# A change to a kernel

A Trainium2 kernel in raw Bass. Each change is traced through the code before it is run; then its result is given, and at the end why.

## The inputs

From the reference program:

~~~python
kernel_name = 'mk_prb_d2_jaxref_r8_79e052'
~~~

The reference program's inputs, by name, type and shape:

~~~text
L0_attn_x: float32 [2, 1024, 256]
L0_attn_A_log: float32 [256, 16]
L0_attn_D_param: float32 [256]
L0_attn_x_proj_w: float32 [160, 256]
L0_attn_dt_proj_w: float32 [256, 128]
L0_attn_dt_proj_b: float32 [256]
L0_ffn_router_w: float32 [8, 256]
L0_ffn_gate_w: float32 [8, 176, 256]
L0_ffn_up_w: float32 [8, 176, 256]
L0_ffn_down_w: float32 [8, 256, 176]
L1_attn_wq_sem: float32 [256, 1024]
L1_attn_wk_sem: float32 [256, 1024]
L1_attn_wq_geo: float32 [256, 1024]
L1_attn_wk_geo: float32 [256, 1024]
L1_attn_wv: float32 [256, 2048]
L1_attn_wo: float32 [2048, 256]
L1_attn_gate_logit: float32 [16]
L1_ffn_gate_w: float32 [60, 256]
L1_ffn_shared_gate_w: float32 [1, 256]
L1_ffn_w13: float32 [60, 352, 256]
L1_ffn_w2: float32 [60, 256, 176]
L1_ffn_se_gate_up_w: float32 [1408, 256]
L1_ffn_se_down_w: float32 [256, 704]
~~~

## The kernel

This version passes the check below. Parts that the changes do not touch are left out, as marked.

~~~python
from contextlib import ExitStack
import numpy as np
import concourse.bass as bass
from concourse import mybir
F32 = mybir.dt.float32
F32R = mybir.dt.float32r
BF16 = mybir.dt.bfloat16
I32 = mybir.dt.int32
U32 = mybir.dt.uint32
ALU = mybir.AluOpType
ACT = mybir.ActivationFunctionType
AX = mybir.AxisListType
P = 128
BATCH, SEQ, D = 2, 1024, 256
T = BATCH * SEQ
NT = T // P
DC = D // P
NG = 4
GT = NT // NG
# ... lines 20 to 26 left out
SHARED = 4
# ... lines 28 to 30 left out
RING = 4
GU_BANK, DN_BANK = (5, 3), (7, 2)
HEADS, QK = 16, 64
# ... lines 34 to 43 left out
def build(nc, x_in, a_log, d_param, xproj, dtproj, dt_bias, router0, w13_0, w2_0,
          router1, w13_1, w2_1, wqkv, wo_h, gate_logit, rope, out, only0=False):
    ctx = ExitStack()
    with ctx:
        def sb(name, shape, dt=F32):
            return ctx.enter_context(nc.sbuf_tensor(name, shape, dt))
        def sem(name):
            return ctx.enter_context(nc.semaphore(name))
        def dram(name, shape, dt=F32):
            return nc.dram_tensor(name, shape, dt).ap()
        ps = ctx.enter_context(nc.psum_tensor("ps", [P, 8, 512], F32))
# ... lines 55 to 61 left out
        xr = sb("xr", [P, NT, D])
# ... lines 63 to 65 left out
        before = sb("before", [P, P], BF16)
# ... lines 67 to 73 left out
        def sb0(name, shape, dt=F32):
            return base0.enter_context(nc.sbuf_tensor(name, shape, dt))
# ... lines 76 to 162 left out
        R0 = Route(TILES0, sorted0, result0, etab0, w13_0, w2_0, TILES0, E0)
        route_buffers(R0, 0, E0, 1, sb0, E0, sb0)
        ring_buffers(R0, 0, sb0)
        base0.close()
        def sbk(name, shape, dt=F32):
            return ctx1.enter_context(nc.sbuf_tensor(name, shape, dt))
# ... lines 169 to 174 stand in the diff
        negmax = sbk("negmax", [P, 2, 8])
        rw1 = sbk("rw1", [P, DC, E1 + 1])
        keep1 = {}
        def alloc_keep1(name, shape, dt=F32):
            return sbk(name, shape, dt)
        kslot = alloc_keep1
        att = ExitStack()
        def sba(name, shape, dt=F32):
            return att.enter_context(nc.sbuf_tensor(name, shape, dt))
        slot_w = kslot("slot1", [P, K1, NT], U32)
        weight_w = kslot("weight1", [P, NT, 8])
        ecoli_w = kslot("ecoli1", [P, 1], I32)
# ... lines 187 to 204 stand in the diff
        over = ExitStack()
# ... lines 206 to 216 stand in the diff
        over2.close()
        att.close()
        over3 = ExitStack()
        ring_buffers(R1, 1, lambda n, sh, dt=F32: over3.enter_context(nc.sbuf_tensor(n, sh, dt)))
        over3.close()
        ctx1.close()
# ... lines 223 to 253 left out
        s_par1 = sem("params1_loaded")
# ... lines 255 to 259 left out
        s_wraw = sem("head_weights_loaded")
        s_wsc = sem("head_weights_scaled")
        s_ws = sem("head_weights_split")
        s_wor = sem("wo_loaded")
        s_wos = sem("wo_split")
        s_rnd = sem("weights_rounded")
        s_S = sem("scores_ready")
        s_max = sem("max_ready")
        s_exp = sem("exp_ready")
        s_T = sem("probs_transposed")
        s_pr = sem("probs_rounded")
        s_pl = sem("probs_split")
        s_b6 = sem("bank6_filled")
        s_a6 = sem("bank6_rounded")
        s_e6 = sem("bank6_taken")
        s_b7 = sem("bank7_filled")
        s_a7 = sem("bank7_rounded")
        s_e7 = sem("bank7_taken")
        s_t2 = sem("rotated")
        s_rot = sem("rotation_added")
        s_qr = sem("qk_rounded")
        s_ql = sem("qk_split")
        s_rinv = sem("sums_inverted")
# ... lines 283 to 285 left out
        def w(eng, s, value):
            if not isinstance(value, int) or value > 0:
                eng.wait_ge(s, value)
        def route_dve(v, r):
# ... lines 290 to 319 left out
            v.tensor_tensor(r.cumx[:], r.cum[:], r.m[:], ALU.subtract).then_inc(r.m_ready, 1)
# ... lines 321 to 327 left out
            half = r.E // 2
# ... lines 329 to 342 left out
        def route_pe(pe, r):
            pe.wait_ge(r.m_ready, 1)
            half = r.E // 2
# ... lines 346 to 366 left out
        def zero_fill(sp, r):
# ... lines 368 to 370 left out
            for q in range(r.zero_dmas):
                n = min(rows, total - q * rows)
                sp.dma_start(r.slots[q * rows:q * rows + n, :].rearrange("(p a) d -> p (a d)", p=P),
                             zeros[:, 0:n * D // P]).then_inc(r.zeroed, 16)
        def tile_steps(eng, r, fn):
            first_shared, end = r.routed // RING, r.tiles_n // RING
# ... lines 377 to 394 left out
        def experts_sp(sp, r):
            def fn(i, q, kind):
                s = i * RING + q
                if kind(0):
# ... lines 399 to 401 left out
                    if kind(0) == 'routed':
                        sp.dma_start(r.xs[:, q], r.slots[bass.ds(s * P, P), :]).then_inc(r.x_loaded[q], 16)
                        sp.dma_start(r.w13[:, q], r.w13_dram[bass.ds(e, 1)].rearrange("o p c n -> (o p) c n")).then_inc(r.w13_loaded[q], 16)
                    else:
                        token_tile = i - r.routed // RING
                        sp.dma_start(r.xs[:, q], xn[:, bass.ds(token_tile, 1), :].rearrange("p o d -> p (o d)")).then_inc(r.x_loaded[q], 16)
# ... lines 408 to 410 left out
        def experts_pool(g, r):
            def load(i, q):
# ... lines 413 to 415 left out
                g.dma_start(r.w2[:, q], r.w2_dram[bass.ds(e, 1)].rearrange("o p c n -> (o p) c n")).then_inc(r.w2_loaded[q], 16)
# ... lines 417 to 426 left out
        def experts_pe(pe, r):
            uses = r.routed // RING
            def fn(i, q, kind):
# ... lines 430 to 454 left out
                if kind(3):
# ... lines 456 to 458 left out
                    if kind(3) == 'routed':
                        pe.wait_ge(r.w2_loaded[b], (turn + 1) * 16)
                        w(pe, r.y_copied, s - 4)
                        bank, begins, ends = DN_BANK[b % 2], True, True
                    else:
# ... lines 464 to 470 left out
                        bank, begins, ends = DN_BANK[0], b == 0, b == SHARED - 1
# ... lines 472 to 476 left out
        def experts_act(act, r):
            def fn(i, q, kind):
                s = i * RING + q
                if kind(0):
                    act.wait_ge(r.xt_ready, s + 1)
                    w(act, r.gu_ready, s - 1)
                    act.copy(r.xt[:, q % 2], ps[:, 4, 0:D]).then_inc(r.xt_copied, 1)
# ... lines 484 to 488 left out
                if kind(3) == 'routed':
# ... lines 490 to 492 left out
                    act.copy(r.yy[:, b], ps[:, DN_BANK[b % 2], 0:D]).then_inc(r.y_copied, 1)
                if kind(4) == 'routed':
                    b = (q - 4) % RING
                    act.wait_ge(r.y_copied, s - 3)
                    act.dma_start(r.result[bass.ds((s - 4) * P, P), :], r.yy[:, b]).then_inc(r.stored[b], 16)
            tile_steps(act, r, fn)
        def experts_dve(v, r):
            def add_result(i, k):
# ... lines 501 to 505 left out
                xi = xr[:, bass.ds(i, 1), :].rearrange("p o d -> p (o d)")
                v.scalar_tensor_tensor(xi, r.got[:, k, :], r.weight[:, bass.ds(i, 1), k], xi, ALU.mult, ALU.add).then_inc(r.added, 1)
            def fn(i, q, kind):
                s = i * RING + q
                if kind(1):
                    b = (q - 1) % 2
                    v.wait_ge(r.tanh_ready, s)
                    v.scalar_tensor_tensor(r.ga[:, b], r.th[:, b], 1.0, ps[:, GU_BANK[b], 0:INNER], ALU.add, ALU.mult).then_inc(r.act_step, 1)
                    v.wait_ge(r.act_step, s)
                    w(v, r.ht_ready, s - 2)
                    v.scalar_tensor_tensor(r.hh[:, b], r.ga[:, b], 0.5, ps[:, GU_BANK[b], INNER:2 * INNER], ALU.mult, ALU.mult).then_inc(r.h_done, 1)
# ... lines 517 to 521 left out
                if kind(3) == 'shared' and q == 2:
                    token_tile = i - 1 - r.routed // RING
                    v.wait_ge(r.dn_done, s - 2)
                    xi = xr[:, bass.ds(token_tile, 1), :].rearrange("p o d -> p (o d)")
                    v.scalar_tensor_tensor(xi, ps[:, DN_BANK[0], 0:D], r.weight[:, bass.ds(token_tile, 1), r.K], xi,
                                           ALU.mult, ALU.add).then_inc(r.shared_added, 1)
                if r.tiles_n > r.routed and (not isinstance(i, int) and kind(0) == 'shared' or isinstance(i, int) and i >= r.tiles_n // RING):
                    add_result(i - 2 - r.routed // RING, q)
            tile_steps(v, r, fn)
        def gather_pool(g, r):
# ... lines 532 to 534 left out
            for i in range(NT):
                for k in range(r.K):
                    if n >= 4:
                        g.wait_ge(r.added, n - 3)
                    g.indirect_dma_start(r.got[:, n % 4, :], None, r.result[:, :],
                                         bass.IndirectOffsetOnAxis(ap=r.slot[:, k, i:i + 1], axis=0)).then_inc(r.gathered[n % 4], 16)
                    n += 1
        def gather_dve(v, r):
            n = 0
            for i in range(NT):
                for k in range(r.K):
                    v.wait_ge(r.gathered[n % 4], 16 * (n // 4 + 1))
                    if k > 0:
                        v.wait_ge(r.added, n)
                    v.scalar_tensor_tensor(xr[:, i, :], r.got[:, n % 4, :], r.weight[:, i, k:k + 1], xr[:, i, :],
# ... lines 550 to 567 stand in the diff
            with eng.Fori(1, HEADS - 1) as h:
                for b in range(BATCH):
# ... lines 570 to 844 stand in the diff
                sp.wait_ge(s_wos, h)
                sp.dma_start(woraw[:], wo_h[bass.ds(h, 1)].rearrange("o p n -> (o p) n")).then_inc(s_wor, 16)
        block = ctx.enter_context(nc.Block())
        @block.sync
        def _(sp):
            for g in range(NG):
                sp.dma_start(xr[:, g * GT:(g + 1) * GT, :],
# ... lines 852 to 866 left out
            for b in range(BATCH):
                with sp.Fori(0, STATES // 2) as j:
                    for q in range(2):
                        it = b * STATES + j * 2 + q
                        sp.wait_ge(s_hc, it + 1)
                        for rows, off in ((brow, 0), (crow, STATES)):
                            sp.dma_start(rows[:, q, :], bc_rows[bass.ds(j * 2 + q + off, 1), b * SEQ:(b + 1) * SEQ]
                                         .to_broadcast([P, SEQ])).then_inc(s_row[q], 16)
            experts_sp(sp, R0)
            if not only0:
                sp.wait_ge(s_xn, 2 * NG)
                sp.dma_start(rw1[:], router1).then_inc(s_par1, 16)
                sp.dma_start(rope_t[:], rope).then_inc(s_par1, 16)
                sp.dma_start(gsc[:, 0, :], gate_logit.to_broadcast([P, HEADS])).then_inc(s_par1, 16)
# ... lines 881 to 888 stand in the diff
                    sp.wait_ge(R1.added, (q + 1) * GT * K1)
                    sp.dma_start(out[q * GT * P:(q + 1) * GT * P, :].rearrange("(i p) d -> p i d", p=P),
                                 xr[:, q * GT:(q + 1) * GT, :]).then_inc(s_out, 16)
                sp.wait_ge(s_out, 16 * NG)
                for q in range(RING):
                    sp.wait_ge(R1.stored[q], 16 * R1.routed // RING)
                sp.wait_ge(R1.zeroed, 16 * R1.zero_dmas)
            if only0:
                sp.wait_ge(R0.added, NT)
                sp.dma_start(out.rearrange("(i p) d -> p i d", p=P), xr[:]).then_inc(s_out, 16)
# ... lines 899 to 903 left out
        def _(g):
# ... lines 905 to 932 left out
                g.tensor_tensor(stat[:, 3, q * GT:(q + 1) * GT], stat[:, 2, q * GT:(q + 1) * GT],
                                neg_half[:, q * GT:(q + 1) * GT], ALU.pow).then_inc(s_rstd, 1)
            g.wait_ge(s_xn, 2 * NG)
            g.affine_select(out=maskb[:], in_=zero_b[:], compare_op=ALU.is_ge, fill=-1e9, base=0,
                            pattern=[[-1, P]], channel_multiplier=1).then_inc(s_mask, 1)
            g.wait_ge(s_mask, 1)
# ... lines 939 to 946 stand in the diff
        @block.vector
        def _(v):
            def ln(first):
                for q in range(NG):
                    sl = slice(q * GT, (q + 1) * GT)
                    st = first + 5 * q
# ... lines 953 to 955 left out
                    if first == 0:
# ... lines 957 to 959 left out
                    step(v.tensor_reduce(stat[:, 0, sl], xr[:, sl, :], AX.X, ALU.add), 1)
                    step(v.tensor_scalar(stat[:, 1, sl], stat[:, 0, sl], -1.0 / D, None, ALU.mult), 2)
                    step(v.tensor_tensor(xn[:, sl, :], xr[:, sl, :], stat[:, 1, sl].unsqueeze(2).to_broadcast([P, GT, D]), ALU.add), 3)
                    s3 = (sw[:].rearrange("p a n -> p (a n)") if first else sq[:, 0:GT * D]).rearrange("p (i d) -> p i d", d=D)
                    step(v.tensor_tensor(s3, xn[:, sl, :], xn[:, sl, :], ALU.mult), 4)
                    step(v.tensor_reduce(stat[:, 0, sl], s3, AX.X, ALU.add), 5)
                    v.tensor_scalar(stat[:, 2, sl], stat[:, 0, sl], 1.0 / D, EPS, ALU.mult, ALU.add).then_inc(s_var, 1)
                    v.wait_ge(s_rstd, first // (5 * NG) * NG + q + 1)
                    v.tensor_tensor(xn[:, sl, :], xn[:, sl, :], stat[:, 3, sl].unsqueeze(2).to_broadcast([P, GT, D]), ALU.mult)\
# ... lines 969 to 978 left out
            v.tensor_tensor(R0.weight[:, :, 0], R0.top[:, :, 1], R0.top[:, :, 0], ALU.subtract).then_inc(s_spa, 1)
            v.wait_ge(s_spa, 2)
            v.tensor_scalar(R0.weight[:, :, 0], R0.weight[:, :, 1], 1.0, None, ALU.add).then_inc(s_spa, 1)
            v.wait_ge(s_spa, 3)
            v.reciprocal(R0.weight[:, :, 0], R0.weight[:, :, 0]).then_inc(s_spa, 1)
            v.wait_ge(s_spa, 4)
            for b in range(BATCH):
# ... lines 986 to 990 left out
                dl = delta[:, :, b * SEQ:(b + 1) * SEQ]
# ... lines 992 to 994 left out
                sstep(v.tensor_scalar(sp_z, sp_e, 2.0, None, ALU.add))
                sstep(v.reciprocal(sp_z, sp_z))
                sstep(v.tensor_tensor(sp_s, sp_e, sp_z, ALU.mult))
                sstep(v.tensor_tensor(sp_z, sp_s, sp_s, ALU.mult))
# ... lines 999 to 1004 left out
                v.tensor_tensor(dx[:, :, b * SEQ:(b + 1) * SEQ], dl, xnT[:, :, b * SEQ:(b + 1) * SEQ], ALU.mult).then_inc(s_delta, 1)
# ... lines 1006 to 1009 left out
            for b in range(BATCH):
                with v.Fori(0, STATES // 2) as j:
                    for q in range(2):
# ... lines 1013 to 1016 left out
                        v.tensor_tensor(state[:, q], dx[:, :, b * SEQ:(b + 1) * SEQ],
                                        brow[:, q, :].unsqueeze(1).to_broadcast([P, DC, SEQ]), ALU.mult).then_inc(s_dbx, 1)
                        v.wait_ge(s_dbx, it + 1)
                        v.wait_ge(s_dec, it + 1)
                        v.tensor_tensor_scan(flat, decay[:, q].rearrange("p c t -> p (c t)"), flat, 0.0,
                                             ALU.mult, ALU.add).then_inc(s_scan, 1)
                        v.wait_ge(s_scan, it + 1)
                        v.tensor_tensor(state[:, q], state[:, q],
                                        crow[:, q, :].unsqueeze(1).to_broadcast([P, DC, SEQ]), ALU.mult).then_inc(s_hc, 1)
                v.wait_ge(s_ysum, 2 + (b + 1) * STATES)
                v.wait_ge(s_dec, (b + 1) * STATES)
                for c in range(DC):
                    last = v.scalar_tensor_tensor(delta[:, c, b * SEQ:(b + 1) * SEQ], xnT[:, c, b * SEQ:(b + 1) * SEQ],
                                                  dpar[:, c:c + 1], ps[:, 2 * c:2 * c + 2, :].rearrange("p a t -> p (a t)"), ALU.mult, ALU.add)
                last.then_inc(s_yT, 1)
            for i in range(NT // 2):
                v.wait_ge(s_yT_ps, i + 1)
                v.tensor_tensor(xr[:, 2 * i:2 * i + 2, :], xr[:, 2 * i:2 * i + 2, :],
                                ps[:, i % 2, :].rearrange("p (a d) -> p a d", a=2), ALU.add).then_inc(s_yadd, 1)
# ... lines 1036 to 1042 left out
            for q in range(NG):
                sl = slice(q * 512, (q + 1) * 512)
                v.wait_ge(s_xnT1, q + 1)
                v.tensor_copy(xnr[:, :, sl], xnT1[:, :, sl]).then_inc(s_split, 1)
                v.wait_ge(s_split, 2 * q + 1)
                v.tensor_tensor(xnl[:, :, sl], xnT1[:, :, sl], xnr[:, :, sl].bitcast(F32), ALU.subtract).then_inc(s_split, 1)
# ... lines 1049 to 1054 left out
            gstep(v.tensor_scalar(gsc[:], gsc[:], 1.0, None, ALU.add))
            gstep(v.reciprocal(gsc[:], gsc[:]))
            gstep(v.tensor_scalar(gsc[:, 1, :], gsc[:, 1, :], -1.0, 1.0, ALU.mult, ALU.add))
            gstep(v.tensor_scalar(gsc[:], gsc[:], QK ** -0.5, None, ALU.mult))
# ... lines 1059 to 1062 left out
            v.tensor_tensor(soft, R1.logit[:, :, 0:E1], top0.to_broadcast([P, NT, E1]), ALU.subtract).then_inc(s_w1, 1)
            v.tensor_tensor(R1.weight[:, :, 0:K1], R1.top[:, :, 0:K1], top0.to_broadcast([P, NT, K1]), ALU.subtract).then_inc(s_w1, 1)
            v.memset(R1.weight[:, :, K1:], 0.0).then_inc(s_w1, 1)
            v.wait_ge(s_w1a, 3)
            v.tensor_reduce(R1.weight[:, :, 5], soft, AX.X, ALU.add).then_inc(s_w1, 1)
            v.tensor_scalar(R1.weight[:, :, K1], R1.weight[:, :, K1], 1.0, None, ALU.add).then_inc(s_w1, 1)
            v.wait_ge(s_w1, 5)
            v.reciprocal(R1.weight[:, :, K1:6], R1.weight[:, :, K1:6]).then_inc(s_w1, 1)
            v.wait_ge(s_w1, 6)
# ... lines 1072 to 1079 stand in the diff
            act.wait_ge(s_par, 96)
            act.activation(alog[:], alog[:], ACT.Exp).then_inc(s_aneg, 1)
            act.wait_ge(s_aneg, 1)
            act.mul(aneg[:], alog[:], -1.0).then_inc(s_aneg, 1)
            for q in range(4):
                act.wait_ge(s_xd, 2 * q + 1)
                act.copy(dtT[:, q * 512:(q + 1) * 512], ps[:, (2 * q) % 4, :]).then_inc(s_xdc, 1)
                act.wait_ge(s_xd, 2 * q + 2)
                act.copy(bcT[:, q * 512:(q + 1) * 512], ps[0:2 * STATES, (2 * q + 1) % 4, :]).then_inc(s_xdc, 1)
            act.wait_ge(s_spa, 1)
            act.activation(R0.weight[:, :, 1], R0.weight[:, :, 0], ACT.Exp).then_inc(s_spa, 1)
            for b in range(BATCH):
                if b:
                    act.wait_ge(s_sp, 10)
                for c in range(DC):
                    for q in range(2):
                        m = b * 4 + c * 2 + q
                        act.wait_ge(s_dp, m + 1)
                        act.activation(sp_x[:, c * SEQ + q * 512:c * SEQ + (q + 1) * 512], ps[:, m % 4, :], ACT.Identity,
# ... lines 1099 to 1106 left out
            for b in range(BATCH):
                with act.Fori(0, STATES // 2) as j:
                    for q in range(2):
                        it = b * STATES + j * 2 + q
                        act.wait_ge(s_hc, it + 1)
                        for c in range(DC):
                            last = act.activation(decay[:, q, c, 1:SEQ], delta[:, c, b * SEQ + 1:(b + 1) * SEQ], ACT.Exp,
                                                  scale=aneg[:, c, bass.ds(j * 2 + q, 1)])
# ... lines 1115 to 1118 left out
            for q in range(NG):
                act.wait_ge(s_xnT1_ps, q + 1)
                for c in range(DC):
                    last = act.copy(xnT1[:, c, q * 512:(q + 1) * 512], ps[:, (q % 2) * 2 + c, :])
                last.then_inc(s_xnT1, 1)
            act.wait_ge(s_par1, 64)
            act.activation(gsc[:], gsc[:], ACT.Exp, scale=-1.0).then_inc(s_gact, 1)
# ... lines 1126 to 1132 left out
        def _(pe):
# ... lines 1134 to 1208 left out
            pe.wait_ge(s_par1, 64)
# ... lines 1210 to 1217 left out
def layouts(v):
# ... lines 1219 to 1233 left out
    wv = heads(v['L1_attn_wv'], P)
    half = QK // 2
# ... lines 1236 to 1262 left out
~~~

## The check

Each version is built for the chip and then run in the instruction-level simulator with its race detector on. The run must end, and the outputs must be finite and agree with the reference within bounds. A version can fail by a data race, a semaphore race, a deadlock, NaN or inf, wrong values, a read of memory that it has not written, or a refusal by the build. The simulator fills memory that was never written with NaN and refuses most reads of bytes that still belong to an earlier tile.

## Change 1, to the kernel above

~~~diff
--- before.py
+++ after.py
@@ -169,6 +169,7 @@
         ctx1 = ExitStack()
         xnr = sbk("xnr", [P, DC, T], F32R)
         xnl = sbk("xnl", [P, DC, T], F32R)
+        xnT1 = sbk("xnT1", [P, DC, T])
         gsc = sbk("gsc", [P, 2, HEADS])
         rowsum = sbk("rowsum", [P, 2, 8])
         rinv = sbk("rinv", [P, 2, 8])
@@ -187,18 +188,16 @@
         etab_w = kslot("etabrow1", [1, 192], I32)
         kept = {"slot1": slot_w, "weight1": weight_w, "ecoli1": ecoli_w, "etabrow1": etab_w}
         wraw = sba("wraw", [P, 3, DC, P])
-        wr = sba("wr", [P, 3, DC, P], F32R)
-        wl = sba("wl", [P, 3, DC, P], F32R)
+        wr = sba("wr", [P, 2, DC, P], F32R)
+        wl = sba("wl", [P, 2, DC, P], F32R)
+        wv = sba("wv", [P, DC, P])
         woraw = sba("woraw", [P, D])
-        wor = sba("wor", [P, D], F32R)
-        wol = sba("wol", [P, D], F32R)
+        wo = sba("wo", [P, D])
         rope_t = sba("rope_t", [P, 2, SEQ])
         qkr = sba("qkr", [P, 2, 2, SEQ], F32R)
         qkl = sba("qkl", [P, 2, 2, SEQ], F32R)
-        vr = sba("vr", [P, 2, 8, P], F32R)
-        vl = sba("vl", [P, 2, 8, P], F32R)
-        otr = sba("otr", [P, 512], F32R)
-        otl = sba("otl", [P, 512], F32R)
+        v = sba("v", [P, 2, 8, P])
+        ot = sba("ot", [P, 512])
         t1 = sba("t1", [P, 2, 512])
         sw = sba("sw", [P, 2, 512])
         maskb = sba("maskb", [P, P], BF16)
@@ -206,11 +205,9 @@
         def sbo(name, shape, dt=F32):
             return over.enter_context(nc.sbuf_tensor(name, shape, dt))
         pb = sbo("pb", [P, 2, SEQ])
-        ptr = sbo("ptr", [P, 8, 512], F32R)
-        ptl = sbo("ptl", [P, 8, 512], F32R)
+        pt = [sbo("pt0", [P, 4, 512]), sbo("pt1", [P, 8, 512])]
         over.close()
         over2 = ExitStack()
-        xnT1 = over2.enter_context(nc.sbuf_tensor("xnT1", [P, DC, T], F32))
         R1 = Route(ALL1, sorted1, result1, etab1, w13_1, w2_1, TILES1, E1 + SHARED)
         route_buffers(R1, 1, E1, K1, lambda n, sh, dt=F32: over2.enter_context(nc.sbuf_tensor(n, sh, dt)), E1 + 1,
                             lambda n, sh, dt=F32: kept[n])
@@ -550,18 +547,16 @@
                                            ALU.mult, ALU.add).then_inc(r.added, 1)
                     n += 1
         ITS = BATCH * HEADS
-        P_RING = 2
         def chunk_of(qt):
             return qt if qt < 4 else 4 + 2 * (qt - 4)
         def chunks(qt):
             return [(chunk_of(qt) + j // 4, j, min(j + 4, qt + 1)) for j in range(0, qt + 1, 4)]
-        LAST7 = 5 + 8 * (ITS - 1)
-        def use7(it, n, last=False):
-            if last:
-                return LAST7 + {'o2': 1, 'o0': 2, 'end': 3}[n]
-            return 5 + 8 * it + {'o2': 1, 0: 2, 1: 3, 2: 4, 3: 5, 4: 6, 'o0': 7, 5: 8}[n]
+        CHUNKS = 12
+        def use7(it, n):
+            return 5 + 5 * it + n + 1
+        OUT1, W2, W3, OUT0, W0, W1, VHALF = range(7)
         def use6(it, n):
-            return 4 * it + {'o3': 0, 'h0': 1, 'o1': 2, 'h1': 3}[n]
+            return 7 * it + n - 1 if not (isinstance(it, int) and it == ITS) else 7 * it + n - 2
         def heads_loop(eng, body):
             for b in range(BATCH):
                 body(0, b, False)
@@ -570,275 +565,292 @@
                     body(h, b, False)
             for b in range(BATCH):
                 body(HEADS - 1, b, b == BATCH - 1)
+        def first(it):
+            return isinstance(it, int) and it == 0
         def three(pe, out_ap, a_r, a_l, b_r, b_l, start, stop):
             pe.matmul(out_ap, a_r, b_r, start=start, stop=False)
             pe.matmul(out_ap, a_l, b_r, start=False, stop=False)
             return pe.matmul(out_ap, a_r, b_l, start=False, stop=stop)
         def att_pe(pe):
-            def scores(it, qt, buf, nxt):
-                n = 8 * it + qt
-                w(pe, s_exp, n - 1)
-                kb = buf
+            def scores(it, qt, buf):
+                w(pe, s_exp, 8 * it + qt - 1)
+                if qt == 4:
+                    w(pe, s_ql, 4 * it + 4)
+                if qt == 8:
+                    w(pe, s_ql, 4 * it + 6)
                 qn = qt % 8
-                if qn == 0:
-                    w(pe, s_ql, 4 * (it + (1 if nxt else 0)) + 4)
                 bank = 2 * (qt % 2)
                 for c in range(0, qn + 1, 4):
                     cols = min(4, qn + 1 - c) * P
                     o = ps[:, bank + c // 4, 0:cols]
                     qs = slice(qn * P, (qn + 1) * P)
                     ks = slice(c * P, c * P + cols)
-                    last = three(pe, o, qkr[:, kb, 0, qs], qkl[:, kb, 0, qs], qkr[:, kb, 1, ks], qkl[:, kb, 1, ks],
+                    last = three(pe, o, qkr[:, buf, 0, qs], qkl[:, buf, 0, qs], qkr[:, buf, 1, ks], qkl[:, buf, 1, ks],
                                  True, qn // 4 != c // 4)
                     if qn // 4 == c // 4:
                         last = pe.matmul(ps[:, bank + c // 4, (qn - c) * P:(qn - c + 1) * P], ident_b[:], maskb[:], start=False, stop=True)
                 last.then_inc(s_S, 1)
-            def piece(it, b, p, target_b, count):
+            def piece(p, target_b, count):
                 w(pe, s_e7, count - 1)
-                tok = target_b * SEQ
-                if p < 4:
-                    wi, half = p // 2, p % 2
-                    sl = slice(tok + half * 512, tok + half * 512 + 512)
+                which, half = p % 2, p // 2
+                sl = slice(target_b * SEQ + half * 512, target_b * SEQ + half * 512 + 512)
+                for c in range(DC):
+                    last = three(pe, ps[:, 7, :], wr[:, which, c], wl[:, which, c], xnr[:, c, sl], xnl[:, c, sl], c == 0, c == DC - 1)
+                last.then_inc(s_b7, 1)
+            def v_half(half, bank, target_b, s_fill):
+                for i in range(4):
+                    t0 = target_b * SEQ + (half * 4 + i) * P
                     for c in range(DC):
-                        last = three(pe, ps[:, 7, :], wr[:, wi, c], wl[:, wi, c], xnr[:, c, sl], xnl[:, c, sl], c == 0, c == DC - 1)
-                else:
-                    for i in range(4):
-                        sl = slice(tok + ((p - 4) * 4 + i) * P, tok + ((p - 4) * 4 + i + 1) * P)
-                        for c in range(DC):
-                            last = three(pe, ps[:, 7, i * P:(i + 1) * P], xnr[:, c, sl], xnl[:, c, sl], wr[:, 2, c], wl[:, 2, c], c == 0, c == DC - 1)
-                last.then_inc(s_b7, 1)
+                        last = pe.matmul(ps[:, bank, i * P:(i + 1) * P], xnT1[:, c, t0:t0 + P], wv[:, c], start=c == 0, stop=c == DC - 1)
+                last.then_inc(s_fill, 1)
             def transposes(it, qt):
                 w(pe, s_exp, 8 * it + qt + 1)
                 for ci, j0, j1 in chunks(qt):
-                    w(pe, s_pl, 12 * it + ci - 1)
+                    if j0 == 4 and qt > 4:
+                        pe.wait_ge(s_pl, 4 * it + qt - 4)
+                    elif j0 == 4:
+                        pe.wait_ge(s_pr, 8 * it + 4)
+                    elif qt == 1:
+                        w(pe, s_pl, 4 * it)
+                    elif qt >= 5 or qt == 0:
+                        w(pe, s_pr, 8 * it + qt)
+                    else:
+                        w(pe, s_pr, 8 * it + qt - 1)
                     for j in range(j0, j1):
                         last = pe.transpose(ps[:, 4 + ci % 2, (j - j0) * P:(j - j0 + 1) * P], pb[:, qt % 2, j * P:(j + 1) * P], ident[:])
                     last.then_inc(s_T, 1)
-            def output(it, buf, g):
-                w(pe, s_pl, 12 * it + (4 if g == 0 else 12))
-                u = use6(it, 'h0' if g == 0 else 'h1')
-                w(pe, s_e6, u - 1)
-                for j in range(4 * g + 4):
+            def output(g, buf, keys):
+                for j in keys:
                     c0 = max(0, j - 4 * g) * P
-                    last = three(pe, ps[:, 6, c0:512], vr[:, buf, j], vl[:, buf, j], ptr[:, j, c0:512], ptl[:, j, c0:512], j == 0, j == 4 * g + 3)
-                last.then_inc(s_b6, 1)
-            def project_out(h, it, which, bank, count, s_fill, s_taken, taken6):
-                w(pe, s_e6, taken6)
-                w(pe, s_taken, count - 1)
+                    last = pe.matmul(ps[:, 6, c0:512], v[:, buf, j], pt[g][:, j, c0:512], start=j == 0, stop=j == 4 * g + 3)
+                if keys[-1] == 4 * g + 3:
+                    last.then_inc(s_b6, 1)
+            def project_out(which, count):
+                w(pe, s_e6, count - 1)
                 for a in range(2):
                     sl = slice((2 * (which % 2) + a) * P, (2 * (which % 2) + a + 1) * P)
-                    last = three(pe, ps[:, bank, a * D:(a + 1) * D], otr[:, sl], otl[:, sl], wor[:], wol[:], True, True)
-                last.then_inc(s_fill, 1)
+                    last = pe.matmul(ps[:, 6, a * D:(a + 1) * D], ot[:, sl], wo[:], start=True, stop=True)
+                last.then_inc(s_b6, 1)
+            def output1(it, b, part):
+                if part == 0:
+                    w(pe, s_e6, use6(it, OUT1) - 1)
+                    pe.wait_ge(s_pr, 8 * it)
+                    pe.wait_ge(s_pl, 4 * it)
+                output(1, 1 - b, (range(0, 3), range(3, 8))[part])
             pe.wait_ge(s_split, 2 * NG)
             pe.wait_ge(s_ws, 1)
-            for p in range(6):
-                piece(0, 0, p, 0, p + 1)
+            for p in range(4):
+                piece(p, 0, p + 1)
+            pe.wait_ge(s_e7, 4)
+            v_half(1, 6, 0, s_b6)
+            v_half(0, 7, 0, s_b7)
             pe.wait_ge(s_mask, 1)
-            pe.wait_ge(s_e7, 6)
-            scores(0, 0, 0, False)
+            pe.wait_ge(s_ql, 4)
+            scores(0, 0, 0)
+            scores(0, 1, 0)
             def body(h, b, last):
                 it = 2 * h + b
                 for qt in range(8):
-                    if qt < 7:
-                        scores(it, qt + 1, b, False)
+                    transposes(it, qt)
+                    if qt < 6:
+                        scores(it, qt + 2, b)
                     elif not last:
-                        pe.wait_ge(s_e7, use7(it, 5))
-                        scores(it, 8, 1 - b, True)
-                    if qt > 0 and qt < 6 and not last:
-                        piece(it, b, qt, 1 - b, use7(it, qt))
-                    transposes(it, qt)
-                    if qt == 0:
-                        if not (isinstance(it, int) and it == 0):
-                            project_out(h, it, 2, 7, use7(it, 'o2', last), s_b7, s_e7, use6(it, 'o3') - 1)
-                            project_out(h, it, 3, 6, use6(it, 'o3'), s_b6, s_e6, use6(it, 'o3') - 1)
-                        if not last:
-                            if b == BATCH - 1:
-                                pe.wait_ge(s_ws, h + 2)
-                            piece(it, b, 0, 1 - b, use7(it, 0))
-                    if qt == 3:
-                        output(it, b, 0)
+                        scores(it, qt + 2, 1 - b)
+                    if qt in (0, 1) and not first(it):
+                        output1(it, b, qt)
+                    if qt in (2, 3, 5, 6) and not last:
+                        if qt == 2 and b == BATCH - 1:
+                            pe.wait_ge(s_ws, h + 2)
+                        p = {2: 0, 3: 1, 5: 2, 6: 3}[qt]
+                        piece(p, 1 - b, use7(it, p))
+                    if qt in (2, 3) and not first(it):
+                        project_out(qt, use6(it, W2 if qt == 2 else W3))
                     if qt == 4:
-                        if b == 0:
+                        w(pe, s_e7, use7(it - 1, 4))
+                        w(pe, s_e6, use6(it, OUT0) - 1)
+                        pe.wait_ge(s_pr, 8 * it + 4)
+                        output(0, b, range(0, 4))
+                    if qt in (5, 6):
+                        if qt == 5 and b == 0:
                             pe.wait_ge(s_wos, h + 1)
-                        project_out(h, it, 0, 7, use7(it, 'o0', last), s_b7, s_e7, use6(it, 'h0'))
-                        project_out(h, it, 1, 6, use6(it, 'o1'), s_b6, s_e6, use6(it, 'h0'))
-                    if qt == 7:
-                        output(it, b, 1)
+                        project_out(qt - 5, use6(it, W0 if qt == 5 else W1))
+                    if qt == 7 and not last:
+                        pe.wait_ge(s_e6, use6(it, VHALF) - 1)
+                        v_half(1, 6, 1 - b, s_b6)
+                        pe.wait_ge(s_e7, use7(it, 4) - 1)
+                        v_half(0, 7, 1 - b, s_b7)
             heads_loop(pe, body)
-            project_out(HEADS, ITS, 2, 7, use7(0, 'end', True), s_b7, s_e7, use6(ITS, 'o3') - 1)
-            project_out(HEADS, ITS, 3, 6, use6(ITS, 'o3'), s_b6, s_e6, use6(ITS, 'o3') - 1)
+            for part in range(2):
+                output1(ITS, 0, part)
+            for which, n in ((2, W2), (3, W3)):
+                project_out(which, use6(ITS, n))
         def att_act(act):
-            def exps(it, qt):
-                n = 8 * it + qt
-                qn, par = qt % 8, qt // 8
-                w(act, s_max, n + 1)
-                w(act, s_T, 12 * it + (chunk_of(qt - 2) + len(chunks(qt - 2)) if qt >= 2 else -(2, 0)[qt]))
-                return qn, n
-            def piece(it, p, buf, count, pieces_before):
-                act.wait_ge(s_b7, count)
-                if p < 4:
-                    w(act, s_rot, pieces_before - 1)
-                    act.copy(sw[64:96, p % 2, :], ps[96:128, 7, :])
-                    act.copy(sw[96:128, p % 2, :], ps[64:96, 7, :]).then_inc(s_a7, 1)
+            def probs(it, qt):
+                act.wait_ge(s_T, CHUNKS * it + chunk_of(qt) + 1)
+                if qt == 0:
+                    w(act, s_b6, use6(it - 1, OUT0))
+                if qt == 4:
+                    w(act, s_b6, use6(it, OUT1))
+                g, j1 = qt // 4, min(4, qt + 1)
+                cols = slice((qt % 4) * P, (qt % 4 + 1) * P)
+                act.copy(pt[g][:, 0:j1, cols], ps[:, 4 + chunk_of(qt) % 2, 0:j1 * P].rearrange("p (j q) -> p j q", q=P)).then_inc(s_pr, 1)
+            def exp_tile(it, qt, b):
+                w(act, s_max, 8 * it + qt + 1)
+                if qt >= 2:
+                    act.wait_ge(s_T, CHUNKS * it + chunk_of(qt - 2) + len(chunks(qt - 2)))
                 else:
-                    act.copy(vr[:, buf, (p - 4) * 4:(p - 3) * 4, :].rearrange("p i d -> p (i d)"), ps[:, 7, :]).then_inc(s_a7, 1)
-            def rounded(it, p, buf, pieces_before):
-                act.wait_ge(s_rot, pieces_before + 1)
-                act.copy(qkr[:, buf, p // 2, (p % 2) * 512:(p % 2 + 1) * 512], t1[:, p % 2, :]).then_inc(s_qr, 1)
-            def exp_tile(it, qt, b):
-                qn, n = exps(it, qt)
-                par = b if qt < 8 else 1 - b
+                    w(act, s_T, CHUNKS * it - (2, 0)[qt])
+                qn, par = qt % 8, b if qt < 8 else 1 - b
                 cols = (qn + 1) * P
                 bank = 2 * (qt % 2)
                 act.activation(pb[:, qt % 2, 0:cols], ps[:, bank:bank + 2, :].rearrange("p a n -> p (a n)")[:, 0:cols], ACT.Exp,
                                bias=negmax[:, par, qn:qn + 1], accum_out=rowsum[:, par, qn:qn + 1]).then_inc(s_exp, 1)
-            for p in range(6):
-                piece(-1, p, 0, p + 1, p)
-                if p < 4:
-                    rounded(-1, p, 0, p)
+            def swap(n, p, count):
+                act.wait_ge(s_b7, count)
+                w(act, s_rot, n - 1)
+                act.copy(sw[64:96, p % 2, :], ps[96:128, 7, :])
+                act.copy(sw[96:128, p % 2, :], ps[64:96, 7, :]).then_inc(s_a7, 1)
+            def rounded(n, p, buf):
+                act.wait_ge(s_rot, n + 1)
+                act.copy(qkr[:, buf, p % 2, (p // 2) * 512:(p // 2 + 1) * 512], t1[:, p % 2, :]).then_inc(s_qr, 1)
+            def v_first(buf, count):
+                act.wait_ge(s_b7, count)
+                act.copy(v[:, buf, 0:4, :].rearrange("p i d -> p (i d)"), ps[:, 7, :]).then_inc(s_e7, 1)
+            def output1(it):
+                act.wait_ge(s_b6, use6(it, OUT1))
+                act.copy(ot[:], ps[:, 6, :]).then_inc(s_e6, 1)
+            for p in range(4):
+                swap(p, p, p + 1)
+                rounded(p, p, 0)
+            v_first(0, 5)
             exp_tile(0, 0, 0)
             def body(h, b, last):
                 it = 2 * h + b
+                n0 = 4 * (it + 1)
                 for qt in range(8):
+                    probs(it, qt)
                     if qt < 7 or not last:
                         exp_tile(it, qt + 1, b)
-                    if qt > 0 and qt < 6 and not last:
-                        piece(it, qt, 1 - b, use7(it, qt), 4 * (it + 1) + qt)
-                    if 2 <= qt < 5 and not last:
-                        rounded(it, qt - 1, 1 - b, 4 * (it + 1) + qt - 1)
-                    for ci, j0, j1 in chunks(qt):
-                        act.wait_ge(s_T, 12 * it + ci + 1)
-                        if ci == 0:
-                            w(act, s_b6, use6(it, 'h1') - 4)
-                        if ci == 4:
-                            act.wait_ge(s_b6, use6(it, 'h0'))
-                        cols = slice((qt % 4) * P, (qt % 4 + 1) * P)
-                        act.copy(ptr[:, j0:j1, cols], ps[:, 4 + ci % 2, 0:(j1 - j0) * P].rearrange("p (j q) -> p j q", q=P)).then_inc(s_pr, 1)
-                    if qt == 0 and not last:
-                        piece(it, 0, 1 - b, use7(it, 0), 4 * (it + 1))
-                    if qt == 1 and not last:
-                        rounded(it, 0, 1 - b, 4 * (it + 1))
-                    if qt in (3, 7):
-                        g = qt // 4
-                        act.wait_ge(s_b6, use6(it, f'h{g}'))
-                        if g == 0:
-                            w(act, s_b6, use6(it, 'o3'))
-                        act.copy(otr[:], ps[:, 6, :]).then_inc(s_a6, 1)
+                    if qt == 1 and not first(it):
+                        output1(it)
+                    if qt in (2, 3, 5, 6) and not last:
+                        p = {2: 0, 3: 1, 5: 2, 6: 3}[qt]
+                        swap(n0 + p, p, use7(it, p))
+                    if qt in (3, 4, 6, 7) and not last:
+                        p = {3: 0, 4: 1, 6: 2, 7: 3}[qt]
+                        rounded(n0 + p, p, 1 - b)
+                    if qt == 7 and not last:
+                        v_first(1 - b, use7(it, 4))
             heads_loop(act, body)
-        def att_dve(v):
+            output1(ITS)
+        def att_dve(dve):
             def max_tile(it, qt, b):
-                qn = qt % 8
-                par = b if qt < 8 else 1 - b
+                qn, par = qt % 8, b if qt < 8 else 1 - b
                 cols = (qn + 1) * P
                 bank = 2 * (qt % 2)
-                v.wait_ge(s_S, 8 * it + qt + 1)
-                v.tensor_reduce(negmax[:, par, qn:qn + 1], ps[:, bank:bank + 2, :].rearrange("p a n -> p (a n)")[:, 0:cols], AX.X, ALU.max,
-                                negate=True).then_inc(s_max, 1)
-            def piece(it, p, buf, count):
-                v.wait_ge(s_a7, count_a7(it, p))
-                if p < 4:
-                    w(v, s_ql, 4 * (it + 1) + p - 1)
-                    v.tensor_tensor(t1[:, p % 2, :], ps[:, 7, :], rope_t[:, 0, (p % 2) * 512:(p % 2 + 1) * 512], ALU.mult).then_inc(s_e7, 1)
-                else:
-                    v.tensor_tensor(vl[:, buf, (p - 4) * 4:(p - 3) * 4, :].rearrange("p i d -> p (i d)"), ps[:, 7, :],
-                                    vr[:, buf, (p - 4) * 4:(p - 3) * 4, :].rearrange("p i d -> p (i d)").bitcast(F32), ALU.subtract).then_inc(s_e7, 1)
-            def count_a7(it, p):
-                return 6 * (it + 1) + p + 1
-            def rest(it, p, buf):
-                n = 4 * (it + 1) + p
-                v.wait_ge(s_qr, n + 1)
-                o = (slice(None), buf, p // 2, slice((p % 2) * 512, (p % 2 + 1) * 512))
-                v.tensor_tensor(qkl[o], t1[:, p % 2, :], qkr[o].bitcast(F32), ALU.subtract).then_inc(s_ql, 1)
-            def add_out(it, which, bank, b_out, count, s_fill, s_taken):
-                v.wait_ge(s_fill, count)
+                dve.wait_ge(s_S, 8 * it + qt + 1)
+                dve.tensor_reduce(negmax[:, par, qn:qn + 1], ps[:, bank:bank + 2, :].rearrange("p a n -> p (a n)")[:, 0:cols], AX.X, ALU.max,
+                                  negate=True).then_inc(s_max, 1)
+            def probs(it, qt):
+                dve.wait_ge(s_T, CHUNKS * it + chunk_of(qt) + 2)
+                cols = slice((qt % 4) * P, (qt % 4 + 1) * P)
+                if qt == 4:
+                    w(dve, s_b6, use6(it, OUT1))
+                dve.tensor_copy(pt[1][:, 4:qt + 1, cols], ps[:, 5, 0:(qt - 3) * P].rearrange("p (j q) -> p j q", q=P)).then_inc(s_pl, 1)
+            def turned(n, p):
+                dve.wait_ge(s_a7, n + 1)
+                w(dve, s_ql, n - 1)
+                dve.tensor_tensor(t1[:, p % 2, :], ps[:, 7, :], rope_t[:, 0, (p // 2) * 512:(p // 2 + 1) * 512], ALU.mult).then_inc(s_e7, 1)
+            def rest(n, p, buf):
+                dve.wait_ge(s_qr, n + 1)
+                o = (slice(None), buf, p % 2, slice((p // 2) * 512, (p // 2 + 1) * 512))
+                dve.tensor_tensor(qkl[o], t1[:, p % 2, :], qkr[o].bitcast(F32), ALU.subtract).then_inc(s_ql, 1)
+            def v_second(buf, count):
+                dve.wait_ge(s_b6, count)
+                dve.tensor_copy(v[:, buf, 4:8, :].rearrange("p i d -> p (i d)"), ps[:, 6, :]).then_inc(s_e6, 1)
+            def add_out(which, b_out, count):
+                dve.wait_ge(s_b6, count)
                 for a in range(2):
                     qn = 2 * which + a
                     i = b_out * 8 + qn
-                    last = v.scalar_tensor_tensor(xr[:, i, :], ps[:, bank, a * D:(a + 1) * D], rinv[:, b_out, qn:qn + 1], xr[:, i, :], ALU.mult, ALU.add)
-                last.then_inc(s_taken, 1)
-            def split_qkv(h):
-                v.wait_ge(s_wraw, (h + 1) * 16)
+                    last = dve.scalar_tensor_tensor(xr[:, i, :], ps[:, 6, a * D:(a + 1) * D], rinv[:, b_out, qn:qn + 1], xr[:, i, :], ALU.mult, ALU.add)
+                last.then_inc(s_e6, 1)
+            def invert(it, g, b):
+                dve.wait_ge(s_exp, 8 * it + 4 * g + 4)
+                dve.reciprocal(rinv[:, b, 4 * g:4 * g + 4], rowsum[:, b, 4 * g:4 * g + 4]).then_inc(s_rinv, 1)
+                dve.wait_ge(s_rinv, 2 * it + g + 1)
+            def split(h):
+                dve.wait_ge(s_wraw, (h + 1) * 16)
                 for part in range(2):
                     sl = slice(part * QK, (part + 1) * QK)
-                    last = v.tensor_scalar(wraw[:, 0, :, sl], wraw[:, 0, :, sl], gsc[:, part, bass.ds(h, 1)], None, ALU.mult)
+                    last = dve.tensor_scalar(wraw[:, 0, :, sl], wraw[:, 0, :, sl], gsc[:, part, bass.ds(h, 1)], None, ALU.mult)
                 last.then_inc(s_wsc, 1)
-                v.wait_ge(s_wsc, h + 1)
-                v.tensor_copy(wr[:], wraw[:]).then_inc(s_rnd, 1)
-                v.wait_ge(s_rnd, 2 * h + 1)
-                v.tensor_tensor(wl[:], wraw[:], wr[:].bitcast(F32), ALU.subtract).then_inc(s_ws, 1)
-            def split_wo(h):
-                v.wait_ge(s_wor, (h + 1) * 16)
-                v.tensor_copy(wor[:], woraw[:]).then_inc(s_rnd, 1)
-                v.wait_ge(s_rnd, 2 * h + 2)
-                v.tensor_tensor(wol[:], woraw[:], wor[:].bitcast(F32), ALU.subtract).then_inc(s_wos, 1)
-            v.wait_ge(s_par1, 64)
-            split_qkv(0)
-            for p in range(6):
-                piece(-1, p, 0, p + 1)
-                if p < 4:
-                    rest(-1, p, 0)
+                dve.tensor_copy(wv[:], wraw[:, 2])
+                dve.wait_ge(s_wsc, h + 1)
+                dve.tensor_copy(wr[:], wraw[:, 0:2]).then_inc(s_rnd, 1)
+                dve.wait_ge(s_rnd, h + 1)
+                dve.tensor_tensor(wl[:], wraw[:, 0:2], wr[:].bitcast(F32), ALU.subtract).then_inc(s_ws, 1)
+            dve.wait_ge(s_par1, 64)
+            split(0)
+            for p in range(4):
+                turned(p, p)
+                rest(p, p, 0)
+            v_second(0, 1)
             max_tile(0, 0, 0)
             def body(h, b, last):
                 it = 2 * h + b
+                n0 = 4 * (it + 1)
                 for qt in range(8):
                     if qt < 7 or not last:
                         max_tile(it, qt + 1, b)
-                    if qt > 0 and qt < 6 and not last:
-                        piece(it, qt, 1 - b, use7(it, qt))
-                    if 2 <= qt < 5 and not last:
-                        rest(it, qt - 1, 1 - b)
-                    for ci, j0, j1 in chunks(qt):
-                        v.wait_ge(s_pr, 12 * it + ci + 1)
-                        cols = slice((qt % 4) * P, (qt % 4 + 1) * P)
-                        v.tensor_tensor(ptl[:, j0:j1, cols], ps[:, 4 + ci % 2, 0:(j1 - j0) * P].rearrange("p (j q) -> p j q", q=P),
-                                        ptr[:, j0:j1, cols].bitcast(F32), ALU.subtract).then_inc(s_pl, 1)
-                    if qt == 0:
-                        if not (isinstance(it, int) and it == 0):
-                            add_out(it, 2, 7, 1 - b, use7(it, 'o2', last), s_b7, s_e7)
-                            add_out(it, 3, 6, 1 - b, use6(it, 'o3'), s_b6, s_e6)
-                        if not last:
-                            piece(it, 0, 1 - b, use7(it, 0))
-                    if qt == 1 and not last:
-                        rest(it, 0, 1 - b)
-                    if qt == 2 and b == 0:
-                        split_wo(h)
-                    if qt == 6 and b == 0 and not (isinstance(h, int) and h == HEADS - 1):
-                        v.wait_ge(s_b7, use7(it, 5))
-                        split_qkv(h + 1)
-                    if qt in (3, 7):
-                        g = qt // 4
-                        v.wait_ge(s_a6, 2 * it + g + 1)
-                        v.tensor_tensor(otl[:], ps[:, 6, :], otr[:].bitcast(F32), ALU.subtract).then_inc(s_e6, 1)
-                        v.wait_ge(s_exp, 8 * it + qt + 1)
-                        v.reciprocal(rinv[:, b, 4 * g:4 * g + 4], rowsum[:, b, 4 * g:4 * g + 4]).then_inc(s_rinv, 1)
-                        v.wait_ge(s_rinv, 2 * it + g + 1)
+                    if qt >= 4:
+                        probs(it, qt)
+                    if qt in (3, 4) and not first(it):
+                        add_out(qt - 1, 1 - b, use6(it, W2 if qt == 3 else W3))
+                    if qt in (6, 7):
+                        add_out(qt - 6, b, use6(it, W0 if qt == 6 else W1))
+                    if qt == 0 and not first(it):
+                        rest(n0 - 1, 3, b)
+                    if qt in (4, 5, 7) and not last:
+                        p = {4: 0, 5: 1, 7: 2}[qt]
+                        rest(n0 + p, p, 1 - b)
+                    if qt in (2, 3, 5, 6) and not last:
+                        p = {2: 0, 3: 1, 5: 2, 6: 3}[qt]
+                        turned(n0 + p, p)
+                    if qt == 0 and b == 1 and not (isinstance(h, int) and h == HEADS - 1):
+                        dve.wait_ge(s_b7, use7(it - 1, 4))
+                        split(h + 1)
+                    if qt in (4, 7):
+                        invert(it, qt // 7, b)
+                    if qt == 4 and b == 0:
+                        dve.wait_ge(s_wor, (h + 1) * 16)
+                        dve.tensor_copy(wo[:], woraw[:]).then_inc(s_wos, 1)
                     if qt == 4:
-                        add_out(it, 0, 7, b, use7(it, 'o0', last), s_b7, s_e7)
-                        add_out(it, 1, 6, b, use6(it, 'o1'), s_b6, s_e6)
-            heads_loop(v, body)
-            add_out(ITS, 2, 7, 1, use7(0, 'end', True), s_b7, s_e7)
-            add_out(ITS, 3, 6, 1, use6(ITS, 'o3'), s_b6, s_e6)
+                        dve.wait_ge(s_b6, use6(it, OUT0))
+                        dve.tensor_copy(ot[:], ps[:, 6, :]).then_inc(s_e6, 1)
+                    if qt == 7 and not last:
+                        v_second(1 - b, use6(it, VHALF))
+            heads_loop(dve, body)
+            for which, n in ((2, W2), (3, W3)):
+                add_out(which, 1, use6(ITS, n))
         def att_pool(g):
             def rotate(n, p):
-                g.wait_ge(s_a7, 6 * (n // 4) + p + 1 if isinstance(n, int) else 6 * n[1] + p + 1)
-                cnt = n if isinstance(n, int) else 4 * n[1] + p
-                half = p % 2
-                g.tensor_tensor(sw[64:128, half, :], sw[64:128, half, :], rope_t[64:128, 1, half * 512:(half + 1) * 512], ALU.mult).then_inc(s_t2, 1)
-                g.wait_ge(s_t2, cnt + 1)
-                g.wait_ge(s_e7, e7_of(n, p))
-                g.tensor_tensor(t1[64:128, half, :], t1[64:128, half, :], sw[64:128, half, :], ALU.add).then_inc(s_rot, 1)
-            def e7_of(n, p):
-                return p + 1 if isinstance(n, int) else use7(n[1] - 1, p)
+                g.wait_ge(s_a7, n + 1)
+                g.tensor_tensor(sw[64:128, p % 2, :], sw[64:128, p % 2, :], rope_t[64:128, 1, (p // 2) * 512:(p // 2 + 1) * 512], ALU.mult).then_inc(s_t2, 1)
+                g.wait_ge(s_t2, n + 1)
+                g.wait_ge(s_e7, 5 * (n // 4) + p + 1 if isinstance(n, int) else 5 * n_it[0] + p + 1)
+                g.tensor_tensor(t1[64:128, p % 2, :], t1[64:128, p % 2, :], sw[64:128, p % 2, :], ALU.add).then_inc(s_rot, 1)
+            n_it = [0]
             g.wait_ge(s_par1, 64)
             for p in range(4):
                 rotate(p, p)
             with g.Fori(1, ITS) as it:
+                n_it[0] = it
                 for p in range(4):
-                    rotate((0, it), p)
+                    rotate(4 * it + p, p)
         def att_sp(sp):
-            for h in (0,):
-                sp.dma_start(wraw[:], wqkv[0]).then_inc(s_wraw, 16)
-                sp.dma_start(woraw[:], wo_h[0]).then_inc(s_wor, 16)
+            sp.dma_start(wraw[:], wqkv[0]).then_inc(s_wraw, 16)
+            sp.dma_start(woraw[:], wo_h[0]).then_inc(s_wor, 16)
             with sp.Fori(1, HEADS) as h:
                 sp.wait_ge(s_ws, h)
                 sp.dma_start(wraw[:], wqkv[bass.ds(h, 1)].rearrange("o p a c n -> (o p) a c n")).then_inc(s_wraw, 16)
@@ -881,8 +893,8 @@
                 sp.dma_start(gsc[:, 1, :], gate_logit.to_broadcast([P, HEADS])).then_inc(s_par1, 16)
                 att_sp(sp)
                 route_sp(sp, R1)
-                sp.wait_ge(s_e6, use6(ITS, 'o3'))
-                sp.wait_ge(s_e7, use7(0, 'end', True))
+                sp.wait_ge(s_e6, use6(ITS, W3))
+                sp.wait_ge(s_e7, use7(ITS - 2, 4))
                 experts_sp(sp, R1)
                 for q in range(NG):
                     sp.wait_ge(R1.shared_added, (q + 1) * GT)
@@ -939,8 +951,8 @@
             route_pool(g, R1)
             g.wait_ge(R1.scattered, 16 * NT * K1)
             att_pool(g)
-            g.wait_ge(s_e6, use6(ITS, 'o3'))
-            g.wait_ge(s_e7, use7(0, 'end', True))
+            g.wait_ge(s_e6, use6(ITS, W3))
+            g.wait_ge(s_e7, use7(ITS - 2, 4))
             experts_pool(g, R1)
             gather_pool(g, R1)
         N_CONST = 10
@@ -1072,8 +1084,8 @@
             v.tensor_tensor(R1.weight[:, :, 0:K1], R1.weight[:, :, 0:K1], R1.weight[:, :, 5:6].to_broadcast([P, NT, K1]), ALU.mult).then_inc(s_w1, 1)
             v.wait_ge(s_w1, 7)
             att_dve(v)
-            v.wait_ge(s_e6, use6(ITS, 'o3'))
-            v.wait_ge(s_e7, use7(0, 'end', True))
+            v.wait_ge(s_e6, use6(ITS, W3))
+            v.wait_ge(s_e7, use7(ITS - 2, 4))
             experts_dve(v, R1)
         @block.scalar
         def _(act):
~~~

### Trace

1. The hunks in order.
   - `xnT1` moves from `over2` to `ctx1`.
   - `wr`/`wl` shrink to two parts. `wv`, `wo`, `v`, `ot` become plain F32. `ptr`/`ptl` become `pt[0]` (4 keys) and `pt[1]` (8 keys).
   - Counters: `use7` has 5 uses of bank 7 per iteration, `use6` has 7 of bank 6, `CHUNKS` is 12.
   - `att_pe`: scores run two tiles ahead, the q/k pieces are reordered, V halves go through banks 6 and 7, and the second output is deferred to the next iteration.
   - `att_act` and `att_dve` share the chunk copies (`s_pr` 8, `s_pl` 4 per iteration) and the taking of banks 6 and 7.
   - `att_pool` and `att_sp`: new counts, simpler first loads.
   - Three queues: new final waits on `s_e6` and `s_e7`.

2. Space per partition. `xnT1` adds 16 KiB to `ctx1`. The `att` buffers lose 2 (`wr`, `wl`), gain 1 (`wv`), lose 1 (`wo`), 8 (`v`) and 2 (`ot`): minus 12. `over` goes from 40 to 8+8+16 = 32. The attention peak falls 4 KiB. The `over2` peak changes by 16-12-16 = -12. The `over3` ring rises 16, but it starts where `att` starts, and `att` plus `over` is about 100 KiB there. The ring shapes are left out; what shows (four slots, `INNER` at most 256) suggests about half of that.

3. Names. `v` is now an SBUF tensor of `build`; `att_dve(dve)` and `att_act` take it by closure, while `route_dve(v, r)` and `def _(v)` shadow it only inside themselves. `ln(first)` shadows the helper `first` only in `ln`. Nothing is captured wrongly.

4. Overlaps. The R1 route buffers now start under `pb`, written by `exp_tile(0, 0, 0)`. Could a route reader still be live? That exp needs `s_S`, whose scores wait `s_ql` 4, which needs `s_rot` from Pool after `g.wait_ge(R1.scattered, ...)`, and DVE work after its weight chain. PE finishes its route work in queue order, and ACT's was waited for by DVE in its weight chain (`s_w1a` 3), before the DVE work that ACT's exp waits for. `route_sp` runs after `att_sp` as before; its body is left out, and `kept` holds the slots and the table row. `xnT1` itself is outside every attention buffer, so V matmuls may read it in every head; PE's `s_split` 8 covers ACT's writes through DVE's copies.

5. Bank 7 counts. Prologue: pieces 1..4, `v_half(0, 7)` is 5. it=0: `use7(0,0)`=6, `use7(0,4)`=10. it=30: `use7(30,4)`=160, the final wait. Each fill waits for the previous take, including p=0 of the next iteration (`count - 1` = `use7(it,4)`). DVE takes four and ACT one, but PE separates them, so no two increments of `s_e7` compete.

6. Bank 6 counts. Prologue V half is 1. it=0: OUT0 2, W0 3, W1 4, VHALF 5. it=1: OUT1 6, W2 7, W3 8, OUT0 9, W0 10, W1 11, VHALF 12. it=31: W1 is 217+5-1 = 221, no VHALF. ITS: 224-2 = 222, then 223, 224. Every fill waits count-1, so ACT's and DVE's increments are ordered too. The prologue fill of bank 6 follows `s_e7` 4, after ACT and DVE have left their earlier phases.

7. Transpose banks. Chunk ci uses bank 4+ci%2 and must follow the reader of ci-2. qt=0: old ci 10 read by ACT, `s_pr` 8it. qt=1: old ci 11 by DVE, `s_pl` 4it. qt=2, 3: `s_pr` 8it+1, 8it+2. qt=4: ci 4 waits 8it+3, ci 5 waits 8it+4 (ci 3). qt=5: ci 6 waits 8it+5, ci 7 waits `s_pl` 4it+1. qt=7: 8it+7 and 4it+3. All match. For qt>=4 ACT reads bank 4 and DVE bank 5, so they do not collide; the Trainium skill's PSUM page makes two engines on one bank and quadrant an error even for two reads.

8. `pt` hazards. `pt[0]` is rewritten at qt=0 after `s_b6` reaches `use6(it - 1, OUT0)`. `pt[1]` is rewritten at qt=4 by both ACT and DVE after `use6(it, OUT1)`. For it=0 that is -1 and `w` skips it. Reads of `pt[g][:, j, c0:512]` name only columns with j at most qt, all written. PE waits `s_pr` 8it+4 for group 0, and 8it with `s_pl` 4it for group 1.

9. Split output group. `output1` part 0 does j=0..2 and part 1 j=3..7 in bank 6. Between them PE touches banks 4/5 and the score banks only. By the PSUM page a start clears bits only in its own bank, so the partial sum survives. V halves run four complete groups in sequence, none open across another start.

10. `v` hazards. ACT writes keys 0..3 and DVE 4..7 of `v[1-b]` at qt=7; the last reader was `output1` at qt 0 and 1, earlier on PE. Group 0 waits `use7(it - 1, 4)`, 5 for it=0. Keys 4..7 are covered by `s_e6` at OUT1.

11. `ot` and `wo`. ACT writes `ot` after OUT1, past W1. DVE writes `ot` at qt=4 after `add_out(3)` saw W3. The `wo` copy stands after that `add_out` too, so the old head's projection is done; PE waits `s_wos` h+1 before W0.

12. Weights. `wv` is copied without an increment. Is it seen by PE? DVE is strict FIFO, and `wl`'s increment of `s_ws` follows behind waits on later instructions. `split(h+1)` at it=2h+1, qt=0 waits `use7(2h,4)`, after both V halves. `s_rnd` is now once per head, matching h+1.

13. Rotation. q/k half 0 is p=0,1, half 1 is p=2,3. Next tile 8 needs `s_ql` 4it+6, tile 4 needs 4it+4: right. `turned` waits n-1: n0 finds the qt=7 rest, n0+1 the qt=0 rest, n0+2 the qt=4 rest, n0+3 the qt=5 rest. `t1` thus has two slots safely, and so has `sw`, whose `swap` waits `s_rot` n-1. Pool's `5*it+p+1` equals `use7(it-1,p)`, and 31 trips match sets 1..31.

14. Deadlock walk. qt=3: PE piece 1 needs DVE `turned` p0 from qt=2; W3 needs DVE's W2 at qt=3. qt=4: OUT0 needs W3 taken, which stands earlier in DVE's qt=4. qt=6: piece 3 precedes W1, ACT swaps it, DVE takes W0 then p3. qt=7: DVE takes W1, PE fills VHALF then bank 7, ACT takes it last, DVE ends with `v_second`. `rest` p2 needs ACT's qt=6 rounding. No cycle appears. `rinv` is inverted at qt 4 and 7, before its uses at 6, 7 and the next 3, 4.

15. Exit. PE's last output waits `s_pr` 256 and `s_pl` 128, freeing banks 4 and 5 for the experts; 224 and 160 are reached. The riskiest new access is the rewrite of `pt[1]` against the deferred output; `w(dve, s_b6, use6(it, OUT1))` and its ACT twin close it. Native F32 products replace three-term splits, so precision should not fall. The forecast is a pass, with residual doubt in the hidden allocations.

Verdict before the run: it passes the check (chance of passing: 82 in 100).

### Result

The version passed the check.

## Why change 1 passed

A near version failed with a data race:

~~~text
PsumBankConflict: PSUM bank conflict (core 0): Activation READ(ps) and the earlier DVE READ(ps) both use PSUM bank 7, partitions 96-127, and nothing orders them: the earlier instruction is DVE instruction #465 and engine Activation is only synchronized with DVE instructions through #464.
Prior Instruction I-2450 : DVE TensorTensor wait:S[bank7_filled]>=1 out=[dt.float32@t1_set:[[1024, 128], [1, 512]]] in=[dt.float32@ps_set+3584:[[4096, 128], [1, 512]], dt.float32@rope_t_set:[[2048, 128], [1, 512]]] op=AluOpType.mult  update:S[bank7_taken]++1
[cut]
~~~

From that version to this one (the hunks that bear on the fault; 3 others are left out):

~~~diff
--- before.py
+++ after.py
@@ -591,7 +591,6 @@
                         last = pe.matmul(ps[:, bank + c // 4, (qn - c) * P:(qn - c + 1) * P], ident_b[:], maskb[:], start=False, stop=True)
                 last.then_inc(s_S, 1)
-            def piece(n, p, target_b, count):
+            def piece(p, target_b, count):
                 w(pe, s_e7, count - 1)
-                w(pe, s_a7, n)
                 which, half = p % 2, p // 2
                 sl = slice(target_b * SEQ + half * 512, target_b * SEQ + half * 512 + 512)
@@ -761,6 +758,6 @@
                     w(dve, s_b6, use6(it, OUT1))
                 dve.tensor_copy(pt[1][:, 4:qt + 1, cols], ps[:, 5, 0:(qt - 3) * P].rearrange("p (j q) -> p j q", q=P)).then_inc(s_pl, 1)
-            def turned(n, p, count):
-                dve.wait_ge(s_b7, count)
+            def turned(n, p):
+                dve.wait_ge(s_a7, n + 1)
                 w(dve, s_ql, n - 1)
                 dve.tensor_tensor(t1[:, p % 2, :], ps[:, 7, :], rope_t[:, 0, (p // 2) * 512:(p // 2 + 1) * 512], ALU.mult).then_inc(s_e7, 1)
@@ -797,5 +794,5 @@
             split(0)
             for p in range(4):
-                turned(p, p, p + 1)
+                turned(p, p)
                 rest(p, p, 0)
             v_second(0, 1)
@@ -820,5 +817,5 @@
                     if qt in (2, 3, 5, 6) and not last:
                         p = {2: 0, 3: 1, 5: 2, 6: 3}[qt]
-                        turned(n0 + p, p, use7(it, p))
+                        turned(n0 + p, p)
                     if qt == 0 and b == 1 and not (isinstance(h, int) and h == HEADS - 1):
                         dve.wait_ge(s_b7, use7(it - 1, 4))
~~~

In every q/k piece, ACT and DVE both read PSUM bank 7. `swap` copies `ps[96:128, 7, :]` and `ps[64:96, 7, :]` into `sw`, while `turned` multiplies all of `ps[:, 7, :]` by `rope_t`. Neither read changes the bank, so checking only for overwrites would not show a need to order them.

The deciding rule is in the message and in the Trainium skill's PSUM page: two engines may not touch one bank and quadrant unordered, even when both only read. The line that keeps this right is `dve.wait_ge(s_a7, n + 1)`. ACT increments `s_a7` on its second copy, so DVE starts after both.

The near version had `dve.wait_ge(s_b7, count)` there, which released both engines on PE's fill. The message names DVE's multiply into `t1`, waiting for `bank7_filled` >= 1, against an ACT read of partitions 96-127. That is the first prologue piece and likely the first copy in `swap`. Its `w(pe, s_a7, n)` in `piece` made PE's refill follow ACT's reads, but did not order the readers.

Here `s_e7` is incremented by a multiply that itself followed `s_a7`. The refill's `w(pe, s_e7, count - 1)` therefore covers ACT's reads too.

The trace in hindsight. The forecast was right. The step that should have decided it is missing. Step 7 applies the rule that even two reads conflict, but only to banks 4 and 5. Step 5 counts who takes bank 7, and step 14 says "ACT swaps it, DVE takes W0 then p3", without quoting the `s_a7` wait that separates the two reads of one piece. Step 2 guessed the ring size from left-out shapes, and step 4 left the body of `route_sp` open. The pass settles space and the simulated ordering, including the deadlock walk; it settles nothing about the chip.

To carry over. When two engines each read the same PSUM bank and quadrant of one fill, check that one reader is ordered after the other's completion, as by the wait on `s_a7` here; a shared wait on the fill, or a refill that waits for both, does not order the reads.
